# A change to a kernel

A Trainium2 kernel in raw Bass. Each change is traced through the code before it is run; then its result is given, and at the end why.

## The inputs

From the reference program:

~~~python
kernel_name = 'mk_gnn_resnorm_d4_gnn_r32_d0b686'
~~~

The reference program's inputs, by name, type and shape:

~~~text
x: float32 [3125, 256]
src: int32 [50000]
dst: int32 [50000]
edge_attr_3: float32 [50000, 3]
edge_weight: float32 [50000]
L0_gnn_weight: float32 [512, 256]
L0_gnn_bias: float32 [256]
L1_gnn_W: float32 [256, 256]
L1_gnn_a_src: float32 [8, 32]
L1_gnn_a_dst: float32 [8, 32]
L1_gnn_edge_W: float32 [256, 3]
L1_gnn_edge_b: float32 [256]
L1_gnn_bias: float32 [256]
L2_gnn_W_gcn: float32 [256, 64]
L2_gnn_b_gcn: float32 [64]
L2_gnn_g0: float32 [64]
L2_gnn_beta0: float32 [64]
L2_gnn_W1: float32 [64, 256]
L2_gnn_a_src1: float32 [4, 64]
L2_gnn_a_dst1: float32 [4, 64]
L2_gnn_b1: float32 [256]
L2_gnn_g1: float32 [256]
L2_gnn_beta1: float32 [256]
L2_gnn_W2: float32 [256, 256]
L2_gnn_a_src2: float32 [4, 64]
L2_gnn_a_dst2: float32 [4, 64]
L2_gnn_b2: float32 [256]
L2_gnn_g2: float32 [256]
L2_gnn_beta2: float32 [256]
L3_gnn_l0_w1: float32 [256, 256]
L3_gnn_l0_b1: float32 [256]
L3_gnn_l0_g1: float32 [256]
L3_gnn_l0_be1: float32 [256]
L3_gnn_l0_w2: float32 [256, 256]
L3_gnn_l0_b2: float32 [256]
L3_gnn_l0_g2: float32 [256]
L3_gnn_l0_be2: float32 [256]
L3_gnn_l1_w1: float32 [256, 256]
L3_gnn_l1_b1: float32 [256]
L3_gnn_l1_g1: float32 [256]
L3_gnn_l1_be1: float32 [256]
L3_gnn_l1_w2: float32 [256, 256]
L3_gnn_l1_b2: float32 [256]
L3_gnn_l1_g2: float32 [256]
L3_gnn_l1_be2: float32 [256]
L3_gnn_l2_w1: float32 [256, 256]
L3_gnn_l2_b1: float32 [256]
L3_gnn_l2_g1: float32 [256]
L3_gnn_l2_be1: float32 [256]
L3_gnn_l2_w2: float32 [256, 256]
L3_gnn_l2_b2: float32 [256]
~~~

## The kernel

This version passes the check below. Parts that the changes do not touch are left out, as marked.

~~~python
from contextlib import ExitStack
import concourse.bass as bass
from concourse import mybir
P = 128
N = 3125
NT = 25
NP = NT * P
E = 50000
ET = 392
EB, EQ = 4, 98
S = ET + NT - 1
SB, SQ = 4, 104
UN, HU = 16, 8
AU = 32
RING = 4
CW = 512
NC = 7
SEQ = [NC - 1] + list(range(NC - 1))
CARRY = NC * CW - ET + 1
PAD_ROW = CARRY - 1
# ... lines 21 to 23 left out
AROW = NT * CW
ACELLS = NC * P * AROW
EDGES_T = (E + P - 1) // P
D = 256
GW = 272
# ... lines 29 to 32 left out
L0U, L0H = 16, 4
L0N = L0U // L0H
L0IT = S // L0U
L0K = S // L0H
QU = 4
# ... lines 38 to 43 left out
I32 = mybir.dt.int32
# ... lines 45 to 47 left out
AX = mybir.AxisListType
ROWS = ["L0_gnn_bias", "L1_gnn_a_src", "L1_gnn_a_dst", "L1_gnn_bias", "L2_gnn_a_src1", "L2_gnn_a_dst1", "L2_gnn_b1",
        "L2_gnn_a_src2", "L2_gnn_a_dst2", "L2_gnn_b2", "L3_gnn_l2_b2", "L2_gnn_b_gcn"]
COLS = ["L2_gnn_g1", "L2_gnn_beta1", "L2_gnn_g2", "L2_gnn_beta2"] + [
    f"L3_gnn_l{l}_{v}" for l in range(3) for v in ("b1", "g1", "be1", "b2", "g2", "be2") if l < 2 or v in ("b1", "g1", "be1")
] + ["L2_gnn_g0", "L2_gnn_beta0"]
def build(nc, a):
    with ExitStack() as ctx:
        def sb(name, shape, dt=F32):
            return ctx.enter_context(nc.sbuf_tensor(name, shape, dt))
# ... lines 58 to 61 left out
        shared_sb = sb("shared_sb", [P, UN * GW + 2 * NP])
        slots = shared_sb[:, 0:AU * GW].rearrange("p (u w) -> p u w", u=AU)
        cols = shared_sb[:, UN * GW:UN * GW + 2 * NP].rearrange("p (c n) -> p c n", c=2)
# ... lines 65 to 70 left out
        alpha = score_sb[:, NT * GW:NT * GW + S * 8].rearrange("p (s h) -> p s h", s=S)
        peak = score_sb[:, NT * GW + S * 8:NT * GW + 2 * S * 8].rearrange("p (s h) -> p s h", s=S)
# ... lines 73 to 79 stand in the diff
        ew_x = sb("ew_x", [P, S])
        drel = sb("drel", [P, S])
# ... lines 82 to 87 left out
        carry_ok = sb("carry_ok", [8, S + 1])
        through_f = sb("through_f", [8, S])
        through_r = sb("through_r", [8, S])
        iota = sb("iota", [P, CW])
        iota_p = sb("iota_p", [P, 1])
        iota_m = sb("iota_m", [P, 1])
        ident = sb("ident", [P, P])
        before = sb("before", [P, P])
        ones = sb("ones", [P, P])
        idx_a = sb("idx_a", [P, AU], I32)
# ... lines 98 to 100 left out
        weights = sb("weights", [P, 4, GW])
        rows = sb("rows", [P, len(ROWS), D])
        vecs = sb("vecs", [P, len(COLS), 2])
        stats = sb("stats", [P, NT, 8])
        mv = sb("mv", [P, NT, 2])
        bnst = sb("bnst", [P, 2, len(BN_CHUNKS), 6])
        bnmv = sb("bnmv", [P, 2, 2])
# ... lines 108 to 115 stand in the diff
        flat_s = shared_sb[:, 0:UN * GW]
        flat_o = onehot[:, :, :].rearrange("p u w -> p (u w)")
# ... lines 118 to 127 left out
        flat_a = accum[:, :, :].rearrange("p t w -> p (t w)")
# ... lines 129 to 142 left out
        srow_i = flat_h[0:SQ, 2048:2560].rearrange("p (b e) -> p b e", b=SB).bitcast(I32)
        attr_g = flat_h[0:SQ, 2560:4608].rearrange("p (b e) -> p b e", b=SB)
# ... lines 145 to 150 stand in the diff
        wide0 = flat_a[:, 2048:2560].bitcast(BF16).rearrange("p (h e) -> p h e", h=2)
        hot_t0 = flat_o[:, 0:1024].rearrange("p (h e) -> p h e", h=2)
# ... lines 153 to 156 left out
        cnt = l0[:, 5632:5632 + L0H]
        l0d = l0[:, 5640:5640 + L0H]
# ... lines 159 to 165 stand in the diff
        adj_d, adj_s, adj_c, adj_p, adj_n = [edge_rows(j).bitcast(I32) for j in range(5)]
        adj_row, adj_m, adj_t = edge_rows(5), edge_rows(6), edge_rows(7)
        prev_i = flat_k[0:EQ, 8 * EB * P:8 * EB * P + EB].bitcast(I32)
# ... lines 169 to 177 stand in the diff
        src_ht = small[:, :, :].rearrange("p t h -> p (t h)").rearrange("p (h t) -> p h t", h=8)
# ... lines 179 to 191 left out
        ps = ctx.enter_context(nc.psum_tensor("ps", [P, 8, 512], F32))
        table = [dram(f"table{k}", (NP, D)) for k in range(3)]
        t_adj = dram("t_adj", (ACELLS, 1), BF16)
        t_key = dram("t_key", (S, P))
# ... lines 196 to 204 left out
        idx_ready = sem("idx_ready")
        msg_ready = sem("msg_ready")
        oh_ready = sem("oh_ready")
        step_mm = sem("step_mm")
# ... lines 209 to 213 left out
        key_in = [sem(f"key_in{h}") for h in range(2)]
# ... lines 215 to 249 left out
        def done(name):
            if name not in stage:
                stage[name] = (sem("s_" + name), 0)
            return stage[name][0]
        def count(name, n):
            return done(name), stage[name][1] + n
# ... lines 256 to 270 left out
        def _(sp):
# ... lines 272 to 282 stand in the diff
            last_dst = a["dst2"].rearrange("(b q) e -> q b e", b=EB)[:, :, P - 1:P]
            put(prev_i[1:EQ, :].unsqueeze(2), last_dst[0:EQ - 1], done("ld_adj"), allow_slow_non_contiguous=True)
            put(prev_i[0:1, 1:EB].unsqueeze(2), last_dst[EQ - 1:EQ, 0:EB - 1], done("ld_adj"), allow_slow_non_contiguous=True)
            first = NP - CARRY
# ... lines 287 to 292 stand in the diff
                    put(t_neigh[k][c * P:(c + 1) * P, :], flat_a[:, 6400:6400 + D], done("zero_tab"))
# ... lines 294 to 301 left out
            sp.wait_ge(*count("pre", 1))
# ... lines 303 to 311 stand in the diff
                    sp.dma_start(wide_src[:, h, :], on_each(t_src, i * L0U + q * L0H, L0H)).then_inc(src_in[h], 16)
            for k in range(NACC):
                sp.wait_ge(*count("l0_scat_all", 1))
                if k >= 2:
# ... lines 316 to 324 stand in the diff
            sp.wait_ge(*count("l0_mm", NT))
            put(weights[:, 0:2, 0:D], a["L1_gnn_W"].rearrange("(c p) n -> p c n", p=P), done("ld_w1"))
            def put_table(k):
# ... lines 328 to 336 stand in the diff
                        sp.wait_ge(*count("hot_s", n + 1))
                        sp.sem_inc(done("sp_go"), 1)
                        if k > 0:
                            sp.wait_ge(*count("hot_t", n - S // QU + 1))
                            sp.sem_inc(done("sp_go"), 1)
# ... lines 342 to 350 stand in the diff
                                             t_attr.rearrange("s (r e) -> r s e", r=12)[:, bass.ds(i * UN + q * QU, QU), :]
# ... lines 352 to 386 left out
            put(a["out"][0:whole * P, :].rearrange("(t p) d -> p t d", p=P), resid[:, 0:whole, :], done("out"))
            put(a["out"][whole * P:N, :], resid[0:N - whole * P, whole, :], done("out"))
# ... lines 389 to 401 stand in the diff
                pool.indirect_dma_start(key_i[:, b, :], None, a["dst2"], at).then_inc(done("key_rows"), 16)
# ... lines 403 to 405 left out
            pool.sem_inc(done("hot_s"), UN // QU)
            pool.sem_inc(done("hot_t"), UN // QU)
            def l0_scatter(k, q, first=False):
                pool.wait_ge(*count("l0_evac", k + 3))
                pool.wait_ge(*count("l0_sidx", k + 1))
                for u in range(L0H):
                    if not first:
                        pool.wait_ge(scat[u], 16 * k)
                    pool.sem_inc(done("l0_prev" if u == L0H - 1 else "pool_go"), 1)
                    pool.indirect_dma_start(t_neigh[u], bass.IndirectOffsetOnAxis(ap=idx_b[:, q * L0H + u:q * L0H + u + 1], axis=0),
                                            msg[:, q * L0H + u, :], None, compute_op=ALU.add).then_inc(scat[u], 16)
# ... lines 417 to 424 left out
            for u in range(L0H):
                pool.wait_ge(scat[u], 16 * L0K)
            pool.sem_inc(done("l0_scat_all"), 1)
            def one_hots(k):
                with pool.Fori(0, S // UN) as i:
                    for q in range(UN // QU):
                        n = 4 * (S // UN) * k + 4 * i + q
                        pool.wait_ge(wide_in[q], 32 * ((S // UN) * k + i + 1))
                        pool.wait_ge(*count("dst_mm", n + 1))
# ... lines 434 to 444 stand in the diff
                pool.wait_ge(*ready)
                for i, n in enumerate(SEQ):
                    if i >= 2:
                        pool.wait_ge(*count("agg_mm_" + name, i - 1))
                    pool.sem_inc(done("pool_go"), 1)
                    for k in range(CT):
                        last = pool.tensor_scalar(ends_at[:, i % 2, k, :], iota[:, :], carry_d[:, n, k:k + 1], None, ALU.is_equal)
# ... lines 452 to 457 stand in the diff
                        pool.sem_inc(done("pool_go"), 1)
                        for u in range(h * HU, h * HU + HU):
                            pool.indirect_dma_start(slots[:, u, 0:w], None, tab,
                                                    bass.IndirectOffsetOnAxis(ap=idx_a[:, u:u + 1], axis=0)).then_inc(gath[h], 16)
# ... lines 462 to 470 left out
        def _(pe):
            pe.sem_inc(step_mm, AU)
# ... lines 473 to 489 left out
            pe.wait_ge(*count("step_mask", EB))
# ... lines 491 to 493 left out
            for o in range(SB):
                for b in range(EB):
# ... lines 496 to 501 stand in the diff
                for b in range(SB):
                    mm = pe.transpose(ps[:, 2 + n, b * SQ:(b + 1) * SQ], t[:, b, :], ident[0:SQ, 0:SQ])
# ... lines 504 to 508 left out
            def l0_x(k, h):
                at = tiles_of(k * L0H, L0H)
                pe.wait_ge(*count("l0_hot", k + 3))
                pe.wait_ge(*count("l0_msg", k + 1))
# ... lines 513 to 516 left out
            def l0_sums(k, h):
                pe.wait_ge(*count("l0_eq", k + 3))
                pe.wait_ge(*count("l0_msg", k + 3))
                pe.wait_ge(*count("l0_evac", k + 1))
# ... lines 521 to 530 left out
            with pe.Fori(0, L0IT - 1) as i:
                for q in range(L0N):
                    l0_quarter(L0N * i + q, q)
# ... lines 534 to 549 stand in the diff
                n0 = t * P
# ... lines 551 to 569 left out
            def look_up(k, H):
                pe.wait_ge(*count(f"scores{k}", 1))
                ahead = 2 if k == 0 else 1
                with pe.Fori(0, S // UN) as i:
                    at = tiles_of(i * UN, UN)
                    for q in range(UN // QU):
# ... lines 576 to 593 left out
                        if k > 0:
                            pe.wait_ge(*count("hot_t", n - S // QU + 1 + UN // QU))
                        pe.wait_ge(*count("dst_used", n + ahead))
                        for j in range(QU):
                            hot = (hot_t if k == 0 else hot_b)[:, q % 2, 1, j * P:(j + 1) * P]
                            if k == 0:
                                mm = pe.matmul(ps[:, 4 + j, 0:GW], hot, hrows[:, bass.ds(at[q * QU + j], 1), :], start=True, stop=True)
# ... lines 601 to 611 stand in the diff
                pe.wait_ge(*count(f"lrelu{k}", 1))
# ... lines 613 to 778 left out
        def _(act):
# ... lines 780 to 798 stand in the diff
                    act.activation(dst[0:p, 0:c, t * P:(t + 1) * P], ps[0:p, bank + t % 4, 0:c * P].rearrange("p (c n) -> p c n", c=c),
                                   ACT.Copy).then_inc(done(name + "_ev"), 1)
# ... lines 801 to 804 left out
            def rows_out(name, w, scale=None):
                for t in range(NT):
                    act.wait_ge(*count(name + "_mm", t + 1))
                    act.activation(hrows[:, t, 0:w], ps[:, 4 + t % 4, 0:w], ACT.Copy,
                                   scale=1.0 if scale is None else scale(t)).then_inc(done(name + "_ev"), 1)
            def encoded():
                with act.Fori(0, S // UN) as i:
                    for q in range(UN // QU):
                        n = 4 * i + q
                        act.wait_ge(wide_in[q], 32 * (i + 1))
                        act.wait_ge(*count("dst_mm", n + 1))
# ... lines 816 to 834 stand in the diff
                        act.wait_ge(wide_in[q], 32 * ((S // UN) * k + i + 1))
                        act.wait_ge(*count("src_mm", n + 1))
# ... lines 837 to 848 stand in the diff
                        act.wait_ge(*ready(t))
                        act.activation(p0(t), src(t), ACT.Copy).then_inc(done("p0_" + name), 1)
                    if t > 0:
                        act.wait_ge(*count("rest_" + name, t))
                        act.activation(p1(t - 1), rest(t - 1), ACT.Copy).then_inc(done("p1_" + name), 1)
            def weights_of(k, H):
                for h in range(H):
                    act.wait_ge(*count(f"peak_t{k}", h + 1))
                    act.activation(peak[:, :, h], ps[:, h % 4, 0:S], ACT.Copy).then_inc(done(f"peak_ev{k}"), 1)
                act.wait_ge(*count(f"alpha_sub{k}", 1))
                act.activation(alpha[:, :, 0:H], alpha[:, :, 0:H], ACT.Exp).then_inc(done(f"exp{k}"), 1)
            turned("l0n", NT, P, 2, neigh_t)
# ... lines 861 to 868 stand in the diff
            root("ln1")
# ... lines 870 to 880 left out
            act.activation(cols[0:64, 0, :], cols[0:64, 0, :], ACT.Identity, bias=bnsc[0:64, 0, 1:2],
                           scale=bnsc[0:64, 0, 0:1]).then_inc(done("gat_in1"), 1)
# ... lines 883 to 888 stand in the diff
                act.activation(small[:, :, 0:4], small[:, :, 0:4], ACT.Exp).then_inc(done(f"self_w{k}"), 1)
# ... lines 890 to 895 left out
            def biased(name, dst, bias):
                n = 0
                for n0, w in NODE_CHUNKS:
                    for m in range(DC):
                        act.wait_ge(*count(name, n + 1))
                        act.activation(dst[:, m, n0:n0 + w], ps[:, 4 + n % 4, 0:w], ACT.Identity,
                                       bias=vec(bias, m)).then_inc(done(name + "_ev"), 1)
# ... lines 903 to 928 left out
        def _(dve):
            chain = [0]
            def link(ins):
                chain[0] += 1
# ... lines 933 to 939 stand in the diff
            link(dve.tensor_scalar(ident[:, :], iota[:, 0:P], iota_p[:, :], None, ALU.is_equal))
# ... lines 941 to 945 left out
            for b in range(EB):
                link(dve.tensor_scalar(te_last[:, b:b + 1], te_last[:, b:b + 1], iota_p[0:EQ, :], float(EQ * b + 1), ALU.add, ALU.add))
                dve.tensor_scalar(mask_t[:, b, :], iota[0:EQ, 0:S], te_last[:, b:b + 1], None, ALU.is_ge).then_inc(done("step_mask"), 1)
            dve.wait_ge(*count("te_ps", 1))
            dve.tensor_copy(te_i[:, :], ps[0:SQ, 1, 0:SB]).then_inc(done("te"), 1)
            link(dve.tensor_tensor(tn_i[:, :], iota[:, 0:S], ps[:, 0, 0:S], ALU.subtract))
# ... lines 952 to 957 stand in the diff
            link(dve.tensor_copy(srow, srow_i))
# ... lines 959 to 964 left out
            dve.tensor_copy(edge_keys[:, 1, :, :], key[:, :, P - 1:P].to_broadcast([SQ, SB, 8])).then_inc(done("keys"), 1)
# ... lines 966 to 994 left out
            link(dve.tensor_copy(ew_x[:, :], ps[:, 3, 0:S]))
# ... lines 996 to 1007 stand in the diff
            dve.tensor_scalar(trash_p, iota_p[:, :], float(TRASH), None, ALU.add).then_inc(done("pre"), 1)
            dve.wait_ge(*count("pre", 1))
            def l0_hot(k, h):
                dve.wait_ge(wide0_in[h], 8 * (k - h) + 16)
                dve.wait_ge(*count("l0_x", k + 1))
                dve.tensor_scalar(hot_t0[:, h, :], wide0[:, h, :], iota_p[:, :], None, ALU.is_equal).then_inc(done("l0_hot"), 1)
            def l0_quarter(k, q, last=False):
                h = q % 2
                half = slice(h * L0H, h * L0H + L0H)
                now = bass.ds(k * L0H, L0H)
# ... lines 1018 to 1021 left out
                dve.tensor_tensor(eq[:, half, :], wide_src[:, h, :].rearrange("p (u e) -> p u e", u=L0H),
                                  src_xf[:, now].unsqueeze(2).to_broadcast([P, L0H, P]), ALU.is_equal).then_inc(done("l0_eq"), 1)
# ... lines 1024 to 1028 left out
                msgs.then_inc(done("l0_msg"), 1)
                dve.wait_ge(*count("l0_eq", k + 3))
                v = tmp[:, 0:L0H * P].rearrange("p (u e) -> p u e", u=L0H)
                dve.tensor_tensor(v, eq[:, half, :], before[:, :].unsqueeze(1).to_broadcast([P, L0H, P]), ALU.mult).then_inc(done("l0_dv"), 1)
                dve.wait_ge(*count("l0_dv", 4 * k + 1))
                dve.tensor_reduce(cnt, v, AX.X, ALU.add).then_inc(done("l0_dv"), 1)
                dve.tensor_scalar(l0d, src_xf[:, now], -1.0, trash_p, ALU.mult, ALU.add).then_inc(done("l0_dv"), 1)
                dve.wait_ge(*count("l0_dv", 4 * k + 3))
                dve.scalar_tensor_tensor(l0m, cnt, 1.0, l0d, ALU.min, ALU.mult).then_inc(done("l0_dv"), 1)
# ... lines 1038 to 1077 stand in the diff
                if k == 1:
                    dve.wait_ge(*count("ld_neigh0", 16))
# ... lines 1080 to 1083 left out
            dve.wait_ge(*count("ld_rows", 16))
# ... lines 1085 to 1133 left out
            def edge_scores(k, H):
                quarters = UN // QU
                per = quarters + 1
                first = per * (S // UN) * k
                with dve.Fori(0, S // UN) as i:
                    dve.tensor_tensor(lo_hot, iota[:, 0:NT].unsqueeze(1).to_broadcast([P, UN, NT]),
                                      src_lo[:, bass.ds(i * UN, UN)].unsqueeze(2).to_broadcast([P, UN, NT]), ALU.is_equal).then_inc(done("sc_dv"), 1)
                    dve.wait_ge(*count("sc_dv", first + per * i + 1))
                    for q in range(quarters):
                        n = 4 * (S // UN) * k + 4 * i + q
                        now = bass.ds(i * UN + q * QU, QU)
                        hot = lo_hot[:, q * QU:(q + 1) * QU, :].unsqueeze(2).to_broadcast([P, QU, H, NT])
                        mix1, mix2 = mixed1[:, q % 2], mixed2[:, q % 2]
                        if q >= 2:
                            dve.wait_ge(*count("sc_dv", first + per * i + q))
                        dve.wait_ge(*count("src_mm", n + 3))
                        if k == 0:
                            for b in range(2):
                                last = dve.tensor_tensor(mix1[:, 2 * b:2 * b + 2, :, 0:NT],
                                                         ps[:, b, 0:2 * NT * H].rearrange("p (u h t) -> p u h t", u=2, h=H),
                                                         hot[:, 2 * b:2 * b + 2], ALU.mult)
# ... lines 1155 to 1162 stand in the diff
                            last.then_inc(done("dst_used"), 1)
                            dve.wait_ge(*count("src_used", n + 3))
                            dve.wait_ge(*count("dst_used", n + 3))
                            dve.tensor_reduce(alpha[:, now, :], mix1, AX.X, ALU.add).then_inc(done("sc_dv"), 1)
                        else:
                            dve.tensor_tensor(mix2[:, :, :, 0:NT], ps[:, q % 2, 0:QU * NT * H].rearrange("p (u h t) -> p u h t", u=QU, h=H),
                                              hot, ALU.mult).then_inc(done("src_used"), 1)
# ... lines 1170 to 1172 left out
                            dve.tensor_reduce(peak[:, now, 4:8], d4[:, :, 4:8, :], AX.X, ALU.add).then_inc(done("dst_used"), 1)
                            dve.wait_ge(*count("src_used", n + 3))
                            dve.wait_ge(*count("dst_used", n + 3))
                            dve.tensor_reduce(alpha[:, now, 0:4], mix2, AX.X, ALU.add).then_inc(done("sc_dv"), 1)
                dve.wait_ge(*count("sc_dv", first + per * (S // UN)))
            def softmax(k, H):
# ... lines 1179 to 1215 left out
                dve.tensor_tensor(al, al, peak[:, :, 0:H], ALU.subtract).then_inc(done(f"alpha_sub{k}"), 1)
# ... lines 1217 to 1223 stand in the diff
                link(dve.tensor_copy(columns, iota[:, 0:P]))
                def prepare(i, h):
                    half, pair = slice(h * HU, h * HU + HU), slice(h % 2 * HU, h % 2 * HU + HU)
                    now = bass.ds(i * AU + h * HU, HU)
                    dve.wait_ge(step_mm, S * g + AU * i + HU * h + HU + AU - UN)
# ... lines 1229 to 1233 left out
                    dve.tensor_tensor(onehot[:, pair, :], columns.unsqueeze(1).to_broadcast([P, HU, P]),
                                      drel[:, now].unsqueeze(2).to_broadcast([P, HU, P]), ALU.is_equal).then_inc(oh_ready, 1)
                    dve.wait_ge(w_ready, (S // HU) * g + 4 * i + h + 1)
                    dve.wait_ge(gath[h], gath_base(g) + 16 * HU * i + 16 * HU)
# ... lines 1238 to 1240 left out
                def add(i, h):
                    dve.load(tn_regs, tn_i[0:1, bass.ds(i * AU + h * HU, HU)])
                    for u in range(HU):
# ... lines 1244 to 1247 left out
                        to = accum[:, bass.ds(at, 1), 0:w]
# ... lines 1249 to 1363 left out
                dve.sem_inc(done("gat_in2" if k == 1 else "elu2"), 1)
# ... lines 1365 to 1369 left out
            for l in range(3):
# ... lines 1371 to 1376 left out
                for i, n in enumerate(SEQ):
                    w = P if i == 0 else CW
                    to = accum_t[:, :, n * CW:n * CW + w]
# ... lines 1380 to 1395 left out
def kernel(**inputs):
# ... lines 1397 to 1413 left out
    for b in range(3):
        arrays["attr_w"][32 * b:32 * b + 12] = np.tile(np.concatenate([v["L1_gnn_edge_W"].T, v["L1_gnn_edge_b"][None]], 0), (3, 1))
# ... lines 1416 to 1419 left out
    rows = np.zeros((len(ROWS), D), np.float32)
# ... lines 1421 to 1423 left out
    vecs = np.zeros((P, len(COLS), 2), np.float32)
# ... lines 1425 to 1437 left out
~~~

## The check

Each version is built for the chip and then run in the instruction-level simulator with its race detector on. The run must end, and the outputs must be finite and agree with the reference within bounds. A version can fail by a data race, a semaphore race, a deadlock, NaN or inf, wrong values, a read of memory that it has not written, or a refusal by the build. The simulator fills memory that was never written with NaN and refuses most reads of bytes that still belong to an earlier tile.

## Change 1, to the kernel above

~~~diff
--- before.py
+++ after.py
@@ -73,7 +73,6 @@
         counts = sb("counts", [P, S], BF16)
         carry_d = sb("carry_d", [P, NC, CT])
         carry_i = sb("carry_i", [P, CT], I32)
-        ones_b = sb("ones_b", [P, 2], BF16)
         src_x = sb("src_x", [P, S], I32)
         src_xf = sb("src_xf", [P, S])
         src_lo = sb("src_lo", [P, S])
@@ -108,8 +107,8 @@
         bnsc = sb("bnsc", [P, 2, 4])
         attr_w = sb("attr_w", [AK, D])
         attr_wb = sb("attr_wb", [AK, D], BF16)
-        carry = sb("carry", [8, S + 2])
-        carry2 = sb("carry2", [8, S])
+        adj_x = sb("adj_x", [P, S], I32)
+        adj_nf = sb("adj_nf", [P, S])
         carry_c = sb("carry_c", [SQ, SB, 8])
         te_last_i = sb("te_last_i", [EQ, EB, 1], I32)
         te_last = sb("te_last", [EQ, EB])
@@ -145,6 +144,8 @@
         attr_b = flat_a[0:SQ, 3072:3072 + SB * 6 * P].bitcast(BF16).rearrange("p (b m e) -> p b m e", b=SB, m=3)
         mask_t = flat_h[0:EQ, 4608:4608 + EB * S].rearrange("p (b s) -> p b s", b=EB)
         tmp = flat_a[:, 0:2048]
+        first_keys, last_keys = flat_a[0:8, 1536:1536 + S], flat_a[0:8, 1952:1952 + S]
+        carry, carry2 = flat_a[0:8, 4352:4352 + S + 2], flat_a[0:8, 4800:4800 + S]
         edge_keys = flat_h[0:SQ, 6272:6272 + 2 * SB * 8].rearrange("p (n b e) -> p n b e", n=2, b=SB)
         neigh_t = flat_h[:, 0:2 * NP].rearrange("p (c n) -> p c n", c=2)
         l0 = resid[:, :, :].rearrange("p t d -> p (t d)")
@@ -159,7 +160,6 @@
         l0m = l0[:, 5648:5648 + L0H]
         trash_p = l0[:, 5656:5657]
         pre4 = l0[:, 5660:5664]
-        adj_x, adj_nf = src_xf[:, :].bitcast(I32), ew_x
         flat_k = score_sb[:, NT * GW:NT * GW + 2 * S * 8]
         def edge_rows(j):
             return flat_k[0:EQ, j * EB * P:(j + 1) * EB * P].rearrange("p (b e) -> p b e", b=EB)
@@ -169,9 +169,9 @@
         prev_f = flat_k[0:EQ, 8 * EB * P + EB:8 * EB * P + 2 * EB]
         carry_j = flat_k[0:EQ, 8 * EB * P + 2 * EB:8 * EB * P + 3 * EB]
         no_key = flat_k[0:S - ET, 9 * EB * P:9 * EB * P + P]
-        wide_key = shared_sb[:, 4608:4608 + 2 * QU * P].rearrange("p (h e) -> p h e", h=2)
-        key_gap = shared_sb[:, 5632:5632 + QU * P]
-        key_eq = shared_sb[:, 6144:6144 + QU * P].bitcast(BF16).rearrange("p (h e) -> p h e", h=2)
+        wide_key = shared_sb[:, 2176:2176 + 2 * L0H * P].rearrange("p (h e) -> p h e", h=2)
+        key_gap = shared_sb[:, 3200:3200 + L0H * P]
+        key_eq = shared_sb[:, 3712:3712 + L0H * P].bitcast(BF16).rearrange("p (h e) -> p h e", h=2)
         ring = {"gcn": shared_sb[:, 0:HOLD * GRP * CW // 2].bitcast(BF16).rearrange("p (r c w) -> p r c w", r=HOLD, c=GRP),
                 "gin": score_sb[:, 0:HOLD * GRP * CW // 2].bitcast(BF16).rearrange("p (r c w) -> p r c w", r=HOLD, c=GRP)}
         ends_at = onehot[:, :, :].rearrange("p u w -> p (u w)").bitcast(BF16).rearrange("p (r k w) -> p r k w", r=2, k=CT)
@@ -272,11 +272,6 @@
             def put(dst, src, s, **how):
                 sp.dma_start(dst, src, **how).then_inc(s, 16)
             put(te_last_i[:, :, :], a["dst2"].rearrange("(b q) e -> q b e", b=EB)[:, :, P - 1:P], done("ld_last"), allow_slow_non_contiguous=True)
-            put(rows[:, :, :], a["rows"], done("ld_rows"))
-            put(vecs[:, :, :], a["vecs"], done("ld_vecs"))
-            put(attr_w[:, :], a["attr_w"], done("ld_attrw"))
-            put(weights[:, :, 0:D], a["L0_gnn_weight"].rearrange("(c p) n -> p c n", p=P), done("ld_w0"))
-            put(cols[:, :, :], a["x_cols"].rearrange("(c p) n -> p c n", p=P), done("ld_x"))
             put(adj_d, a["dst2"].rearrange("(b q) e -> q b e", b=EB), done("ld_adj"))
             put(adj_s, a["src2"].rearrange("(b q) e -> q b e", b=EB), done("ld_adj"))
             sp.wait_ge(*count("carry_set", 1))
@@ -287,6 +282,14 @@
             put(carry_i[P - first + 1:P, 0:1], a["dst2"][0:first - 1, P - 1:P], done("ld_adj"), allow_slow_non_contiguous=True)
             put(carry_i[:, 1:CT].unsqueeze(2), a["dst2"][first - 1:first - 1 + (CT - 1) * P, P - 1:P].rearrange("(k p) e -> p k e", p=P),
                 done("ld_adj"), allow_slow_non_contiguous=True)
+            put(rows[:, :, :], a["rows"], done("ld_rows"))
+            put(vecs[:, :, :], a["vecs"], done("ld_vecs"))
+            put(attr_w[:, :], a["attr_w"], done("ld_attrw"))
+            put(weights[:, :, 0:D], a["L0_gnn_weight"].rearrange("(c p) n -> p c n", p=P), done("ld_w0"))
+            put(cols[:, :, :], a["x_cols"].rearrange("(c p) n -> p c n", p=P), done("ld_x"))
+            sp.wait_ge(*count("adj_rows", 1))
+            put(t_key[0:ET, :].rearrange("(b q) e -> q b e", b=EB), adj_t, done("key_out"))
+            put(t_key[ET:S, :], no_key, done("key_out"))
             sp.wait_ge(*count("zeroed", 1))
             for k in range(NACC):
                 for c in range((NP + P) // P):
@@ -303,9 +306,13 @@
             put(hrows[:, :, 0:D], a["x_pad"].rearrange("(t p) d -> p t d", p=P), done("ld_xh"))
             def on_each(t, first, n):
                 return t[bass.ds(first, n), :].rearrange("s e -> (s e)").unsqueeze(0).to_broadcast([P, n * P])
+            sp.wait_ge(*count("key_out", 32))
             with sp.Fori(0, L0IT) as i:
                 for q in range(L0N):
                     k, h = L0N * i + q, q % 2
+                    sp.wait_ge(*count("key_used", k + 1))
+                    sp.sem_inc(done("sp_go"), 1)
+                    sp.dma_start(wide_key[:, h, :], on_each(t_key, i * L0U + q * L0H, L0H)).then_inc(key_in[h], 16)
                     sp.wait_ge(*count("l0_hot", k + 1))
                     sp.wait_ge(*count("l0_eq", k + 1))
                     sp.dma_start(wide0[:, h, :], on_each(t_drel, i * L0U + q * L0H, L0H)).then_inc(wide0_in[h], 16)
@@ -316,9 +323,6 @@
                     sp.wait_ge(*count("l0_summed", k - 1))
                 into = [flat_a[:, 0:NT * D], flat_h[:, 0:NT * D]][min(k, 1)] if k < 2 else flat_h[:, 0:NT * D]
                 put(into.rearrange("p (t d) -> p t d", t=NT), t_neigh[k][0:NP, :].rearrange("(t p) d -> p t d", p=P), done(f"ld_neigh{k}"))
-            sp.wait_ge(*count("adj_rows", 1))
-            put(t_key[0:ET, :].rearrange("(b q) e -> q b e", b=EB), adj_t, done("key_out"))
-            put(t_key[ET:S, :], no_key, done("key_out"))
             for name, n in (("l0_pre", L0K + 2), ("l0_msg", L0K + 2), ("l0_sidx", L0K)):
                 sp.wait_ge(*count(name, n))
             put(resid[:, :, :], a["x_pad"].rearrange("(t p) d -> p t d", p=P), done("ld_xrow"))
@@ -328,9 +332,7 @@
                 sp.wait_ge(*count(["l1_ev", "gat1_ev", "gat2_ev"][k], NT))
                 put(table[k].rearrange("(t p) d -> p t d", p=P), hrows[:, :, 0:D], done(f"table{k}"))
             def score_rows(k):
-                sp.wait_ge(*count(f"scores{k}", 1))
-                if k == 0:
-                    sp.wait_ge(*count("key_out", 32))
+                sp.wait_ge(*(count("l0n_ev", NT), count("gcnt_ev", NT), count("gat_in2", 1))[k])
                 with sp.Fori(0, S // UN) as i:
                     for q in range(UN // QU):
                         n = 4 * (S // UN) * k + 4 * i + q
@@ -342,9 +344,7 @@
                         for j, t in enumerate((t_hi, t_drel)):
                             sp.dma_start(wide[:, q, j, :], on_each(t, i * UN + q * QU, QU)).then_inc(wide_in[q], 16)
                         if k == 0:
-                            sp.wait_ge(*count("key_used", 4 * i + q + 1))
-                            sp.sem_inc(done("sp_go"), 1)
-                            sp.dma_start(wide_key[:, q % 2, :], on_each(t_key, i * UN + q * QU, QU)).then_inc(key_in[q % 2], 16)
+                            sp.wait_ge(*count("scores0", 1))
                             sp.wait_ge(*count("enc_free", 4 * i + q + 1))
                             for b in range(3):
                                 sp.dma_start(attr_c[32 * b:32 * b + 12, q % 2, :, :],
@@ -389,13 +389,12 @@
             sp.wait_ge(*count("out", 32))
         @block.gpsimd
         def _(pool):
+            pool.memset(carry_i[:, :], -100000)
+            pool.memset(prev_i, -1).then_inc(done("carry_set"), 1)
             pool.memset(flat_a[:, 6400:6400 + D], 0.0).then_inc(done("zeroed"), 1)
             pool.iota(iota[:, :], [[1, CW]], 0, 0, allow_small_or_imprecise_dtypes=True).then_inc(done("iota"), 1)
             pool.iota(iota_p[:, :], [[0, 1]], 0, 1, allow_small_or_imprecise_dtypes=True).then_inc(done("iota"), 1)
             pool.memset(ones[:, :], 1.0).then_inc(done("iota"), 1)
-            pool.memset(ones_b[:, :], 1.0).then_inc(done("ones_b"), 1)
-            pool.memset(carry_i[:, :], -100000)
-            pool.memset(prev_i, -1).then_inc(done("carry_set"), 1)
             pool.wait_ge(*count("te", 1))
             for b in range(SB):
                 at = bass.IndirectOffsetOnAxis(ap=te_i[:, b:b + 1], axis=0)
@@ -434,11 +433,10 @@
                         pool.sem_inc(done("pool_go"), 1)
                         pool.tensor_scalar(hot_b[:, q % 2, 1, :], wide[:, q, 1, :], iota_p[:, :], None, ALU.is_equal).then_inc(done("hot_t"), 1)
             def adjacency():
-                pool.wait_ge(*count("adj_zero", 16 * NC))
+                pool.wait_ge(*count("adj_zero", 16 * NT))
+                pool.wait_ge(*count("counted", L0K + 2))
+                pool.sem_inc(done("pool_go"), 1)
                 for j in range(EDGES_T):
-                    if j % UN == 0:
-                        pool.wait_ge(*count("counted", j // UN + 1))
-                        pool.sem_inc(done("pool_go"), 1)
                     pool.indirect_dma_start(t_adj, bass.IndirectOffsetOnAxis(ap=adj_x[:, j:j + 1], axis=0), counts[:, j:j + 1],
                                             None).then_inc(adj_scat, 16)
             def carry_ends(name, ready):
@@ -452,6 +450,7 @@
                     last.then_inc(done("ends_" + name), 1)
             def gathers(g, tab, w, ready, n):
                 pool.wait_ge(*count(ready, n))
+                pool.wait_ge(*count("sc_dv", (UN // QU + 1) * (S // UN) * (g + 1)))
                 with pool.Fori(0, S // AU) as i:
                     for h in range(AU // HU):
                         pool.wait_ge(idx_ready, (S // HU) * g + 4 * i + h + 1)
@@ -496,6 +495,10 @@
                     mm = pe.matmul(ps[0:SQ, 1, o:o + 1], mask_t[:, b, o * SQ:(o + 1) * SQ], ones[0:EQ, 0:1],
                                    start=(b == 0), stop=(b == EB - 1))
             mm.then_inc(done("te_ps"), 1)
+            pe.wait_ge(*count("adj_rows", 1))
+            for b in range(EB):
+                mm = pe.transpose(ps[:, 7, b * EQ:(b + 1) * EQ], adj_t[:, b, :], ident[0:EQ, 0:EQ])
+            mm.then_inc(done("adj_tp"), 1)
             pe.wait_ge(*count("keys", 1))
             pe.wait_ge(*count("ew_rows", 16 * SB))
             for n, t in enumerate((srow, ew_g, drow)):
@@ -534,16 +537,11 @@
             for q in range(L0N):
                 l0_quarter(L0K - L0N + q, q if q < L0N - 1 else L0N + 1)
             pe.wait_ge(*count("l0_evac", L0K + 2))
-            pe.wait_ge(*count("adj_rows", 1))
-            for b in range(EB):
-                mm = pe.transpose(ps[:, 7, b * EQ:(b + 1) * EQ], adj_t[:, b, :], ident[0:EQ, 0:EQ])
-            mm.then_inc(done("adj_tp"), 1)
             pe.wait_ge(*count("l0_summed", NACC - 1))
             turn("l0n", NT, D, P, lambda t, c: flat_a[:, t * D + c * P:t * D + c * P + P], 0)
             pe.wait_ge(*count("l0n_ev", NT))
             pe.wait_ge(*count("ld_x", 16))
             pe.wait_ge(*count("ld_w0", 16))
-            pe.wait_ge(*count("adj_ev", 1))
             for t in range(NT):
                 if t >= 4:
                     pe.wait_ge(*count("l0_ev", t - 3))
@@ -601,11 +599,6 @@
                             else:
                                 mm = pe.matmul(ps[:, 2 + q % 2, 24 * j:24 * j + 24], hot, dst_b[:, bass.ds(at[q * QU + j], 1), :, :],
                                                start=True, stop=True)
-                        if k == 0:
-                            pe.wait_ge(*count("key_eq", 4 * i + q + 1))
-                            for j in range(QU):
-                                to = GW + q * QU + j
-                                mm = pe.matmul(ps[:, 4, to:to + 1], key_eq[:, q % 2, j * P:(j + 1) * P], ones_b[:, 0:1], start=True, stop=True)
                         mm.then_inc(done("dst_mm"), 1)
                 pe.wait_ge(*count("dst_used", 4 * (S // UN) * (k + 1) + 2))
             def max_segments(k, H):
@@ -780,19 +773,30 @@
             act.sem_inc(done("l0_evac"), 2)
             act.sem_inc(done("enc_done"), 2)
             act.wait_ge(*count("pre", 1))
-            with act.Fori(0, L0IT) as i:
-                for q in range(L0N):
-                    k, h = L0N * i + q, q % 2
+            def l0_evac(i, q):
+                k, h = L0N * i + q, q % 2
+                act.wait_ge(key_in[h], 8 * (k - h) + 16)
+                for j in range(L0H):
+                    last = act.activation(key_gap[:, j * P:(j + 1) * P], wide_key[:, h, j * P:(j + 1) * P], ACT.Abs,
+                                          bias=adj_nf[:, bass.ds(i * L0U + q * L0H + j, 1)])
+                last.then_inc(done("key_used"), 1)
+                act.wait_ge(*count("key_used", k + 3))
+                act.wait_ge(*count("counted", k + 1))
+                act.activation(key_eq[:, h, :], key_gap, ACT.Relu, bias=ones[:, 0:1], scale=-1.0).then_inc(done("key_eq"), 1)
+                if True:
                     act.wait_ge(*count("l0_pre", k + 3))
                     act.wait_ge(*count("l0_prev", k + 1))
                     act.activation(msg[:, q * L0H:q * L0H + L0H, :].rearrange("p u d -> p (u d)"),
                                    ps[:, 4 + 2 * h:6 + 2 * h, :].rearrange("p b d -> p (b d)"), ACT.Copy).then_inc(done("l0_evac"), 1)
-            for n in range(NC):
-                if n == 0:
-                    act.wait_ge(*count("zeroed", 1))
-                    act.wait_ge(*count("l0_scat_all", 1))
-                act.dma_start(t_adj.rearrange("(n p c w) o -> n p c (w o)", n=NC, p=P, c=NT)[n],
-                              flat_a[:, 6400:6400 + CW // 2].bitcast(BF16).unsqueeze(1).to_broadcast([P, NT, CW])).then_inc(done("adj_zero"), 16)
+            act.wait_ge(*count("zeroed", 1))
+            nothing = flat_a[:, 6400:6400 + CW // 2].bitcast(BF16).unsqueeze(1).to_broadcast([P, NC, CW])
+            by_source = t_adj.rearrange("(n p c w) o -> p n c (w o)", n=NC, p=P, c=NT)
+            with act.Fori(0, NT) as i:
+                act.dma_start(by_source[:, :, bass.ds(i, 1), :].rearrange("p n c w -> p n (c w)"), nothing).then_inc(done("adj_zero"), 16)
+                for q in range(L0N):
+                    l0_evac(i, q)
+            for q in range(L0N):
+                l0_evac(L0IT - 1, q)
             def turned(name, n_tiles, p, c, dst, bank=0):
                 for t in range(n_tiles):
                     act.wait_ge(*count(name + "_tp", t + 1))
@@ -816,19 +820,11 @@
                         act.activation(apart[:, :, :], wide[:, q, :, :], ACT.Abs, bias=iota_m[:, :]).then_inc(done("apart"), 1)
                         act.wait_ge(*count("apart", n + 1))
                         act.activation(hot_t[:, q % 2, :, :], apart[:, :, :], ACT.Relu, bias=ones[:, 0:1], scale=-1.0).then_inc(done("hot_s"), 1)
-                        act.wait_ge(key_in[q % 2], 16 * (2 * i + q // 2 + 1))
-                        for j in range(QU):
-                            last = act.activation(key_gap[:, j * P:(j + 1) * P], wide_key[:, q % 2, j * P:(j + 1) * P], ACT.Abs,
-                                                  bias=adj_nf[:, bass.ds(i * UN + q * QU + j, 1)])
-                        last.then_inc(done("key_used"), 1)
-                        act.wait_ge(*count("key_used", n + 3))
-                        act.activation(key_eq[:, q % 2, :], key_gap, ACT.Relu, bias=ones[:, 0:1], scale=-1.0).then_inc(done("key_eq"), 1)
                         act.wait_ge(*count("dst_used", 4 * i + q + 1))
                         act.wait_ge(*count("enc_free", 4 * i + q + 3))
                         act.activation(enc[:, q * QU:q * QU + QU, :], ps[:, 2:4, :].rearrange("p b (j d) -> p (b j) d", j=2),
                                        ACT.Relu).then_inc(done("enc_done"), 1)
             def src_one_hots(k):
-                act.wait_ge(*count(f"scores{k}", 1))
                 with act.Fori(0, S // UN) as i:
                     for q in range(UN // QU):
                         n = 4 * (S // UN) * k + 4 * i + q
@@ -837,12 +833,16 @@
                         act.activation(apart[:, q % 2, :], wide[:, q, 0, :], ACT.Abs, bias=iota_m[:, :]).then_inc(done("apart"), 1)
                         act.wait_ge(*count("apart", 4 * (S // UN) * k + 4 * i + q + 1))
                         act.activation(hot_b[:, q % 2, 0, :], apart[:, q % 2, :], ACT.Relu, bias=ones[:, 0:1], scale=-1.0).then_inc(done("hot_s"), 1)
+            def index(g, i, h):
+                act.wait_ge(step_mm, S * g + AU * i + HU * h + HU)
+                act.activation(idx_a[:, h * HU:h * HU + HU], src_x[:, bass.ds(i * AU + h * HU, HU)], ACT.Copy).then_inc(idx_ready, 1)
+            def first_indices(g):
+                for h in range(AU // HU):
+                    index(g, 0, h)
             def indices(g):
-                with act.Fori(0, S // AU) as i:
+                with act.Fori(1, S // AU) as i:
                     for h in range(AU // HU):
-                        act.wait_ge(step_mm, S * g + AU * i + HU * h + HU)
-                        act.activation(idx_a[:, h * HU:h * HU + HU], src_x[:, bass.ds(i * AU + h * HU, HU)],
-                                       ACT.Copy).then_inc(idx_ready, 1)
+                        index(g, i, h)
             def split(name, n, src, p0, rest, p1, ready):
                 for t in range(n + 1):
                     if t < n:
@@ -861,8 +861,8 @@
             root("ln0")
             turned("x1", NT, P, 2, cols)
             rows_out("l1", GW)
-            act.wait_ge(*count("scores0", 1))
             encoded()
+            first_indices(0)
             weights_of(0, 8)
             indices(0)
             root("deg")
@@ -883,6 +883,7 @@
             for k in (1, 2):
                 rows_out(f"gat{k}", GW)
                 src_one_hots(k)
+                first_indices(k)
                 weights_of(k, 4)
                 indices(k)
                 act.wait_ge(*count(f"self_sub{k}", 1))
@@ -933,7 +934,7 @@
                 ins.then_inc(dv, 1)
                 dve.wait_ge(dv, chain[0])
             dve.sem_inc(step_acc, RING)
-            for name, n in (("src_used", 2), ("dst_used", 2), ("l0_eq", 2), ("l0_msg", 2), ("l0_hot", 2), ("key_used", 2)):
+            for name, n in (("src_used", 2), ("dst_used", 2), ("l0_eq", 2), ("l0_msg", 2), ("l0_hot", 2), ("key_used", 2), ("counted", 2)):
                 dve.sem_inc(done(name), n)
             tn_regs = [dve.alloc_register(f"tn{u}") for u in range(HU)]
             dve.wait_ge(*count("iota", 3))
@@ -952,6 +953,34 @@
             for b in range(SB):
                 link(dve.tensor_scalar(pre4[0:SQ, b:b + 1], ps[0:SQ, 1, b:b + 1], iota_p[0:SQ, :], float(-SQ * b), ALU.subtract, ALU.add))
             link(dve.tensor_scalar(pre4[0:SQ, :], pre4[0:SQ, :], float(P), None, ALU.mult))
+            dve.wait_ge(*count("ld_adj", 16 * 6))
+            link(dve.tensor_copy(prev_f, prev_i))
+            link(dve.tensor_copy(adj_row, adj_d))
+            for b in range(EB):
+                link(dve.tensor_scalar(carry_j[:, b:b + 1], iota_p[0:EQ, :], float(CARRY + EQ * b), None, ALU.add))
+                last = dve.tensor_scalar(adj_m[:, b, :], adj_row[:, b, :], prev_f[:, b:b + 1], None, ALU.is_equal)
+            link(last)
+            link(dve.tensor_scalar(adj_row, adj_row, float(PAD_ROW), None, ALU.min))
+            for b in range(EB):
+                last = dve.scalar_tensor_tensor(adj_t[:, b, :], adj_row[:, b, :], carry_j[:, b:b + 1], adj_m[:, b, :], ALU.subtract, ALU.mult)
+            link(last)
+            link(dve.tensor_tensor(adj_row, adj_row, adj_t, ALU.subtract))
+            link(dve.tensor_copy(adj_d, adj_row))
+            link(dve.tensor_scalar(adj_n, adj_d, 9, None, ALU.logical_shift_right))
+            link(dve.tensor_scalar(adj_p, adj_s, P - 1, None, ALU.bitwise_and))
+            link(dve.tensor_scalar(adj_c, adj_s, 7, None, ALU.logical_shift_right))
+            link(dve.scalar_tensor_tensor(adj_row, adj_c, float(CW), adj_row, ALU.mult, ALU.add))
+            link(dve.scalar_tensor_tensor(adj_row, adj_p, float(AROW), adj_row, ALU.mult, ALU.add))
+            link(dve.memset(no_key, -1.0))
+            dve.scalar_tensor_tensor(adj_t, adj_n, float(P * AROW - CW), adj_row, ALU.mult, ALU.add).then_inc(done("adj_rows"), 1)
+            link(dve.tensor_copy(carry_d[:, 0, :], carry_i[:, :]))
+            for n in range(1, NC):
+                last = dve.tensor_scalar(carry_d[:, n, :], carry_d[:, 0, :], float(-CW * n), None, ALU.add)
+            link(dve.memset(adj_nf[:, ET:S], 0.0))
+            dve.wait_ge(*count("adj_tp", 1))
+            dve.tensor_copy(adj_x[:, 0:ET], ps[:, 7, 0:ET])
+            dve.tensor_scalar(adj_nf[:, 0:ET], ps[:, 7, 0:ET], -1.0, None, ALU.mult).then_inc(done("adj_ev"), 1)
+            dve.wait_ge(*count("adj_ev", 1))
             dve.wait_ge(*count("key_rows", 16 * SB))
             dve.wait_ge(*count("src_rows", 16 * SB))
             link(dve.tensor_copy(key, key_i))
@@ -996,12 +1025,12 @@
             link(dve.tensor_scalar(lo_i, src_x[:, :], 7, None, ALU.logical_shift_right))
             link(dve.tensor_copy(src_lo[:, :], lo_i))
             link(dve.tensor_copy(drel[:, :], ps[:, 4, 0:S]))
-            link(dve.tensor_copy(carry[:, 0:S], ps[0:8, 5, 0:S]))
-            link(dve.tensor_tensor(carry2[:, :], carry[:, 0:S], ps[0:8, 6, 0:S], ALU.is_equal))
+            link(dve.tensor_copy(first_keys, ps[0:8, 5, 0:S]))
+            link(dve.tensor_tensor(last_keys, first_keys, ps[0:8, 6, 0:S], ALU.is_equal))
             link(dve.memset(carry_ok[:, :], 0.0))
-            link(dve.tensor_tensor(carry_ok[:, 1:S], carry[:, 1:S], ps[0:8, 6, 0:S - 1], ALU.is_equal))
-            link(dve.tensor_tensor(through_f[:, :], carry_ok[:, 0:S], carry2[:, :], ALU.mult))
-            link(dve.tensor_tensor(through_r[:, :], carry_ok[:, 1:S + 1], carry2[:, :], ALU.mult))
+            link(dve.tensor_tensor(carry_ok[:, 1:S], first_keys[:, 1:S], ps[0:8, 6, 0:S - 1], ALU.is_equal))
+            link(dve.tensor_tensor(through_f[:, :], carry_ok[:, 0:S], last_keys, ALU.mult))
+            link(dve.tensor_tensor(through_r[:, :], carry_ok[:, 1:S + 1], last_keys, ALU.mult))
             barrier_of(carry_ok[:, :])
             barrier_of(through_f[:, :])
             barrier_of(through_r[:, :])
@@ -1038,40 +1067,14 @@
                 dve.wait_ge(*count("l0_dv", 4 * k + 4))
                 dve.wait_ge(*count("l0_prev", k + 1))
                 dve.tensor_tensor(idx_b[:, q * L0H:q * L0H + L0H], l0m, src_xf[:, now], ALU.add).then_inc(done("l0_sidx"), 1)
+                dve.wait_ge(*count("key_eq", k + 1))
+                dve.tensor_reduce(counts[:, now], key_eq[:, h, :].rearrange("p (u e) -> p u e", u=L0H), AX.X, ALU.add).then_inc(done("counted"), 1)
             l0_hot(0, 0)
             with dve.Fori(0, L0IT - 1) as i:
                 for q in range(L0N):
                     l0_quarter(L0N * i + q, q)
             for q in range(L0N):
                 l0_quarter(L0K - L0N + q, q, last=(q == L0N - 1))
-            dve.wait_ge(*count("ld_adj", 16 * 6))
-            link(dve.tensor_copy(prev_f, prev_i))
-            link(dve.tensor_copy(adj_row, adj_d))
-            for b in range(EB):
-                link(dve.tensor_scalar(carry_j[:, b:b + 1], iota_p[0:EQ, :], float(CARRY + EQ * b), None, ALU.add))
-                last = dve.tensor_scalar(adj_m[:, b, :], adj_row[:, b, :], prev_f[:, b:b + 1], None, ALU.is_equal)
-            link(last)
-            link(dve.tensor_scalar(adj_row, adj_row, float(PAD_ROW), None, ALU.min))
-            for b in range(EB):
-                last = dve.scalar_tensor_tensor(adj_t[:, b, :], adj_row[:, b, :], carry_j[:, b:b + 1], adj_m[:, b, :], ALU.subtract, ALU.mult)
-            link(last)
-            link(dve.tensor_tensor(adj_row, adj_row, adj_t, ALU.subtract))
-            link(dve.tensor_copy(adj_d, adj_row))
-            link(dve.tensor_scalar(adj_n, adj_d, 9, None, ALU.logical_shift_right))
-            link(dve.tensor_scalar(adj_p, adj_s, P - 1, None, ALU.bitwise_and))
-            link(dve.tensor_scalar(adj_c, adj_s, 7, None, ALU.logical_shift_right))
-            link(dve.scalar_tensor_tensor(adj_row, adj_c, float(CW), adj_row, ALU.mult, ALU.add))
-            link(dve.scalar_tensor_tensor(adj_row, adj_p, float(AROW), adj_row, ALU.mult, ALU.add))
-            link(dve.memset(no_key, -1.0))
-            dve.scalar_tensor_tensor(adj_t, adj_n, float(P * AROW - CW), adj_row, ALU.mult, ALU.add).then_inc(done("adj_rows"), 1)
-            link(dve.tensor_copy(carry_d[:, 0, :], carry_i[:, :]))
-            for n in range(1, NC):
-                last = dve.tensor_scalar(carry_d[:, n, :], carry_d[:, 0, :], float(-CW * n), None, ALU.add)
-            link(dve.memset(adj_nf[:, ET:S], 0.0))
-            dve.wait_ge(*count("adj_tp", 1))
-            dve.tensor_copy(adj_x[:, 0:ET], ps[:, 7, 0:ET])
-            dve.tensor_scalar(adj_nf[:, 0:ET], ps[:, 7, 0:ET], -1.0, None, ALU.mult).then_inc(done("adj_ev"), 1)
-            dve.wait_ge(*count("adj_ev", 1))
             sums = flat_a[:, 0:NT * D]
             for k in range(1, NACC):
                 dve.wait_ge(*count(f"ld_neigh{k}", 16))
@@ -1155,8 +1158,6 @@
                             last.then_inc(done("src_used"), 1)
                             dve.wait_ge(*count("enc_done", 4 * i + q + 3))
                             dve.wait_ge(*count("dst_mm", n + 3))
-                            if q == quarters - 1:
-                                dve.tensor_copy(counts[:, bass.ds(i * UN, UN)], ps[:, 4, GW:GW + UN]).then_inc(done("counted"), 1)
                             dve.tensor_copy(mix1[:, :, :, NT + 32:NT + 33], ps[:, 4:8, D + 8:D + 16].unsqueeze(3))
                             last = dve.tensor_tensor(mix1[:, :, :, NT:NT + 32], enc[:, q * QU:q * QU + QU, :].rearrange("p u (h d) -> p u h d", h=8),
                                                      ps[:, 4:8, 0:D].rearrange("p u (h d) -> p u h d", h=8), ALU.mult)
@@ -1217,7 +1218,7 @@
                 dve.wait_ge(*count(f"exp{k}", 1))
                 if H == 4:
                     link(dve.tensor_tensor(peak[:, :, 4:8], al, peak[:, :, 0:4], ALU.mult))
-                dve.wait_ge(*count("adj_zero", 16 * NC))
+                dve.wait_ge(*count("adj_zero", 16 * NT))
                 link(dve.memset(accum[:, :, :], 0.0))
             def add_up(g, w, H):
                 columns = ps[:, 7, 0:P]
~~~

### Trace

1. Hunks in order.
   - `ones_b` goes. `carry`, `carry2` lose their own tensors, and `adj_x`, `adj_nf` gain them ([P, S], S = 392+25-1 = 416).
   - `first_keys`, `last_keys`, `carry`, `carry2` become views of `flat_a`.
   - `wide_key`, `key_gap`, `key_eq` move within `shared_sb`.
   - SP: the row, vector and weight loads move later; the `t_key` store moves before the zeroing; `t_key` loads move into the L0 loop; `score_rows` starts on other counts.
   - Pool: memsets are reordered, `adjacency` waits once, `gathers` gains an `sc_dv` wait.
   - PE: `adj_tp` transposes move early; the counting matmuls go.
   - ACT: `l0_evac` does the key work; `adj_zero` is 25 DMAs; `first_indices` is split off.
   - DVE: the adjacency block moves early; `counted` comes from a reduce; `adj_zero` waits for 16*NT.

2. Space. Removed per partition: `ones_b` 4 B, `carry` 1672 B, `carry2` 1664 B. Added: 2×1664 = 3328 B. The net is -12 B, so space does not grow.

3. Key buffers in `shared_sb`, L0H*P = 512. `wide_key` covers 2176..3200, `key_gap` 3200..3712, and `key_eq` 3712..4224 in floats (512 floats = 1024 bf16 = 2×512). These are disjoint from each other. `shared_sb` is 16*272+2*3200 = 10752 wide; `cols` begins at 4352, so the views end below `cols`. The old `key_eq`, 6144..6656, lay inside `cols`; the new one does not, so the early `ld_x` load is not hit. Whether `wide_src` or other L0 views occupy 2176..4224 is on lines left out (118 to 165).

4. Semaphores of the key loop. L0K = 104, L0IT = 26, four quarters each. SP waits `key_used` >= k+1; DVE seeds 2. At k=0 and k=1 the seed is enough; at k=2 it needs 3, which ACT's quarter 0 gives. ACT waits `key_in[h]` >= 8*(k-h)+16: k=0 gives 16, k=2 gives 32, k=103, h=1 gives 832 = 16*52. Each half has one load in flight: the load for k+2 is issued only after `key_used` k+3, which follows ACT's read of k. That closes mixed increments.

5. `key_eq` writing: ACT waits `counted` >= k+1, seeded 2. Quarter k overwrites half h after DVE's reduce of k-2 (seed 2 + k-1 = k+1). DVE reads after `key_eq` >= k+1. `key_gap` at k+1 is overwritten by Abs after the Relu of k on the same engine, with no wait on `key_eq`. Is that a write-after-read race? Both run on ScalarE, which is strict FIFO, and both stream elements in ascending order; the later writer follows the earlier reader. The previous form had `key_used` n+3 followed by Relu and the next Abs in the same order, in code that passed, and the loop's wait for the next key data stands between. The four Abs instructions write apart, and the wait for k+3 follows the last, whose completion in FIFO order covers the rest.

6. Deadlock in the L0 loop? SP at k waits for `key_used` k+1, `l0_hot` k+1 and `l0_eq` k+1. ACT at k needs `counted` k+1 (DVE at k-2), `l0_pre` k+3 and `l0_prev` k+1. DVE at the end of quarter k waits `key_eq` k+1, which ACT increments in quarter k before waiting for `l0_pre`. ACT reaches quarter k after the evac of k-1, which needs `l0_pre` k+2 and `l0_prev` k. PE's `l0_sums` for k needs `l0_eq`, `l0_msg` and `l0_evac` k+1, i.e. the evac of k-2. Pool's scatter of k-1 needs `l0_evac` k+2, the evac of k-1, and `l0_sidx` k. DVE's `l0_sidx` k+1 comes before the new wait. Each of these needs points to an equal or earlier quarter, and DVE's new equal-quarter need (`key_eq` k) depends on ACT's k-1 evac, which depends on PE's sums of k-1 after DVE's `l0_msg` of k-1, already passed. `l0_hot(0, 0)` is hoisted; the call for k+1 is in an omitted line of `l0_quarter`. No cycle is visible.

7. ACT's `adj_zero` in a `Fori(0, 25)`: `by_source[:, :, ds(i,1), :]` is p n 1 w; the rearrange "p n c w -> p n (c w)" with c=1 yields [P,7,512], equal to `nothing`'s [P, NC, CW]. Strides n = P*AROW, p = AROW, c = CW: 25*7 covers everything. `l0_evac` runs for i in 0..24, then `L0IT - 1` = 25: 26 trips. The readers wait 16*25 = 400. Many DMAs share the semaphore, but the final full count is waited for, so all have landed.
   The source at flat_a 6400..6656 holds zeros. DVE's `memset(accum, 0.0)` waits for `adj_zero` 16*NT. `into` for k=0 is `flat_a[:, 0:NT*D]` = 0..6400, below it. `flat_a` is 25*272 = 6800 long.

8. The moved adjacency block. It uses `flat_k` in `score_sb` (offset 25*272 = 6800 and up; 2*416*8 = 6656 floats). `no_key` ends at 9*512+128 = 4736. `adj_t` is row 7: 3584..4096. `te_ps` comes first, and `iota` is met. The DVE waits `ld_adj` 96: `adj_d`, `adj_s`, two `prev_i` and two `carry_i` puts make 6. SP waits `carry_set`, now Pool's first work, before the `prev_i` puts. `iota` no longer precedes `carry_set`; nothing among those puts needs it.
   PE's transposes read `adj_t` after `adj_rows`, with `ident` written by DVE earlier. They go to bank 7, columns 0..392. The key/srow turns visible use banks 2+n, up to 4, and DVE reads 5 and 6. PE order is `te_ps`, then `adj_tp`, then `keys`; DVE order is `te`, adjacency, then `keys`. These agree.

9. SP order: the `t_key` store waits for `adj_rows` ahead of the `zeroed` work. Does DVE's path to `adj_rows` need anything SP issues later? It needs `ld_last` (the first put) and `ld_adj`, both issued earlier. Its other visible waits are `iota` and `te_ps`; omitted lines 959 to 964 come after. PE reaches `te_ps` after `step_mask`. It closes.
   Pool waits `te` 1, given by DVE before the block. The `ld_rows` moves only delay loads.

10. `carry` views. `first_keys` at 1536..1952 and `last_keys` at 1952..2368 of `flat_a[0:8]`; `wide0` is 2048..2560, `tmp` 0..2048. `last_keys` overlaps `wide0`, and `first_keys` overlaps `tmp`. Last reads: `through_r` from `last_keys`, linked, before `pre` 1. SP waits `pre` (line 302) before `wide0` loads. DVE writes `tmp` later. What of `attr_b`: 3072 + 4*6*128 = 6144, from partition 0:104? It overlaps `carry` at 4352..4770 and `carry2` at 4800..5216. `carry`'s remaining uses (later scans) are in omitted lines, so their timing cannot be set. `flat_a` is `accum`: the later `memset(accum)` and the segment maxima precede `add_up`, and `carry` used in `max_segments` during softmax comes before the memset. The neighbour load and the zeros source: into 0..6400 is read by `l0n` transposes long before scores.
   Can `carry` be live from early on? The early values now live in `first_keys`/`last_keys`, so the later names start fresh.

11. `src_xf`, `ew_x` lose their alias: `adj_x` was `src_xf`, `adj_nf` was `ew_x`. Both now have own bytes, needed because `src_xf` is read in L0. `adj_x` columns 392..416 unwritten: `EDGES_T` = 391, so `adjacency` reads j up to 390. `adj_nf` 392..416 is memset to 0. `key_gap` there is |-1 + 0| = 1, giving Relu(0) = 0. ACT reads `adj_nf` after `pre`, which follows the linked `adj_ev` wait.

12. `counted`: seeds 2 + 104 = L0K+2; Pool waits exactly that once, ordering all `counts` columns. `counts` is BF16, and `tensor_reduce` ADD from bf16 `key_eq` writes bf16. Would the low-precision accumulation check refuse it? The previous `counts` came from PSUM by `tensor_copy`; this one is a bf16-output add reduction. The visible bf16 reductions: `cnt` and `alpha` are of `l0`/score_sb dtype, F32 presumably. Whether DVE is under an allow-low-precision context is on omitted lines (e.g. around the `nc.Block`). The Trainium skill does not say that such an output is illegal; VectorE computes in fp32 internally, and counts up to 128 are exact in bf16.

13. `score_rows` now starts on `l0n_ev` for k=0. `wide` could share memory with buffers still used, but the rows wait `hot_s`, and `attr_c` loads still wait `scores0`. The bytes of `wide` are omitted. For k=1 the start is `gcnt_ev`, for k=2 `gat_in2`. ACT's `encoded` drops `scores0`, yet reads `wide` after `wide_in`. `enc` and `apart` positions are omitted; PE's attribute product needs `attr_c`, hence `scores0`. `first_indices(0)` writes `idx_a` before `weights_of`; Pool's added `sc_dv` wait, 5*26*(g+1) = 130*(g+1), equals DVE's `first + per*26`, so gathers into `slots` (which alias shared views) start after the score loops.
   `slots` spans `AU*GW` = 8704 and overlaps `cols`; the gathers also wait `ready` (`table0`).

14. Forecast. The riskiest visible access is the bf16 `counts` reduce; next are the earlier starts on `wide` and the `flat_a` views. The key loop closes with `count("counted", k + 1)` and `count("key_used", k + 1)`, and the zeroing with `16 * NT`. No printed line shows a fault, so the version is expected to pass, with residual risk in overlaps on omitted lines.

Verdict before the run: it passes the check (chance of passing: 66 in 100).

### Result

The version was refused by the build.

~~~text
ValueError: Not accumulating in float32! This might be a precision bug. Fix or silence `with nc.allow_low_precision(reason=...):`
  line 1436, in kernel: build(nc, aps)
  line 929, in build: @block.vector
  line 1075, in _: l0_quarter(L0N * i + q, q)
  line 1071, in l0_quarter: dve.tensor_reduce(counts[:, now], key_eq[:, h, :].rearrange("p (u e) -> p u e", u=L0H), AX.X, ALU.add).then_inc(done("counted"), 1)
~~~

## Trying a fix

Step 12 raised this question but left it open. The message refuses line 1071 in `l0_quarter`: `dve.tensor_reduce` adds 128 elements of `key_eq` into `counts[:, now]`, and `counts` is declared BF16. Change 1 added that reduce; the kernel before it filled `counts` from PSUM by `tensor_copy`. Exact small integers do not matter, because the build tests the output dtype. A repair can reduce into F32 and convert afterwards, with the converted values ordered before the scatter. `adj_nf` is F32 of shape [P, S], and ACT's last printed read of quarter k's columns precedes `key_eq` k + 1, on which DVE waits. Those columns can hold the sums, so no scratch is added and no quarter reuses another's columns. No other printed add reduction writes a tensor declared BF16.

~~~diff
--- before.py
+++ after.py
@@ -435,5 +435,5 @@
             def adjacency():
                 pool.wait_ge(*count("adj_zero", 16 * NT))
-                pool.wait_ge(*count("counted", L0K + 2))
+                pool.wait_ge(*count("counted", L0K + 3))
                 pool.sem_inc(done("pool_go"), 1)
                 for j in range(EDGES_T):
@@ -1069,5 +1069,5 @@
                 dve.tensor_tensor(idx_b[:, q * L0H:q * L0H + L0H], l0m, src_xf[:, now], ALU.add).then_inc(done("l0_sidx"), 1)
                 dve.wait_ge(*count("key_eq", k + 1))
-                dve.tensor_reduce(counts[:, now], key_eq[:, h, :].rearrange("p (u e) -> p u e", u=L0H), AX.X, ALU.add).then_inc(done("counted"), 1)
+                dve.tensor_reduce(adj_nf[:, now], key_eq[:, h, :].rearrange("p (u e) -> p u e", u=L0H), AX.X, ALU.add).then_inc(done("counted"), 1)
             l0_hot(0, 0)
             with dve.Fori(0, L0IT - 1) as i:
@@ -1076,4 +1076,6 @@
             for q in range(L0N):
                 l0_quarter(L0K - L0N + q, q, last=(q == L0N - 1))
+            dve.wait_ge(*count("counted", L0K + 2))
+            dve.tensor_copy(counts[:, :], adj_nf[:, :]).then_inc(done("counted"), 1)
             sums = flat_a[:, 0:NT * D]
             for k in range(1, NACC):
~~~

The reduce now writes F32, and one `tensor_copy` converts all 416 columns after `counted` reaches 106. Its own increment makes 107, the count on which Pool now waits, while ACT needs at most 104. ACT's reads of the overwritten columns end before `key_eq`, and no space is added. The remaining risk is a second fault that the refusal hid: an overlap of the moved key buffers, `wide` or the carry views on left-out lines, or a left-out reader of `adj_nf`. Chance of passing: 72 in 100.

The patched version failed with a data race.

~~~text
RaceCondition: Single-core race (core 0)
WRITE(shared_sb) without proper synchronization with prior op READ(shared_sb) which is Activation instruction #6, but this WRITE is only synchronized with Activation instructions through #5.
Prior Instruction I-11026 : ACT Activation wait:S[s_counted]>=R[Activation_tmp_11023] out=[dt.bfloat16@shared_sb_set+7424:[[21504, 128], [1, 512]]] in=[dt.float32@shared_sb_set+3200:[[10752, 128], [1, 512]], dt.float32@ones_set:[[128, 128], [1, 1]], -1, 0] func=ActivationFunctionType.Relu  update:S[s_key_eq]++1
Current Instruction I-11037 : ACT Activation out=[dt.float32@shared_sb_set+3200:[[10752, 128], [1, 128]]] in=[dt.float32@shared_sb_set+2688:[[10752, 128], [1, 128]], dt.float32@adj_nf_set:R[Activation_tmp_11035][[416, 128], [1, 1]], 1, 0] func=ActivationFunctionType.Abs 
~~~

### A second try, on top of the first

The refusal is gone; the build now passes and a race that it hid shows. Both instructions are ACT's: the Relu into `key_eq` reads `key_gap` at 3200 of `shared_sb`, and the next quarter's first Abs overwrites its first 128 elements. ACT is synchronized only through instruction #5, the last Abs, by `key_used` k + 3; the Relu is #6. Step 5 let this pass on queue order. In the old loop later waits lay between them; change 1 moved the pair without one. A wait for `key_eq` k + 1 after the Relu supplies the order on ACT itself. The reverse slip is likely in `encoded`: `apart` is single, its Relu into `hot_t` was covered by the removed `key_used` wait, and whether `enc_free` covers it rests on left-out lines. A wait for `hot_s`, past its seed of 4, closes that too.

~~~diff
--- before.py
+++ after.py
@@ -784,4 +784,5 @@
                 act.wait_ge(*count("counted", k + 1))
                 act.activation(key_eq[:, h, :], key_gap, ACT.Relu, bias=ones[:, 0:1], scale=-1.0).then_inc(done("key_eq"), 1)
+                act.wait_ge(*count("key_eq", k + 1))
                 if True:
                     act.wait_ge(*count("l0_pre", k + 3))
@@ -821,4 +822,5 @@
                         act.wait_ge(*count("apart", n + 1))
                         act.activation(hot_t[:, q % 2, :, :], apart[:, :, :], ACT.Relu, bias=ones[:, 0:1], scale=-1.0).then_inc(done("hot_s"), 1)
+                        act.wait_ge(*count("hot_s", n + 1 + UN // QU))
                         act.wait_ge(*count("dst_used", 4 * i + q + 1))
                         act.wait_ge(*count("enc_free", 4 * i + q + 3))
~~~

`key_eq` has no seed and one increment a quarter, so k + 1 means that this quarter's Relu has ended before the next Abs. `hot_s` has Pool's four seeds and one increment a quarter, so n + 5 covers quarter n. Both waits count ACT's own earlier work, and Pool's seeds come before its long loops, so no cycle arises. What remains is an overlap or a lost ordering further on, in `wide`, the carry views or left-out lines. Chance of passing: 70 in 100.

The patched version passed the check.

The run confirms the F32 sums, their late cast and both new waits together, in the simulator only; the patched version was not run on a chip. The patch cures both faults. ACT now waits for the Relu into `key_eq` and the Relu into `hot_t` to end before it goes on. The `hot_s` wait guesses at left-out lines, was not tested alone, and may be more order than needed. The second try's "moved the pair without one" is false: `l0_pre`, `l0_prev` and `key_in` waits stand between, but none covers that Relu.

## Why change 1 failed

The rule is the builder's: an add reduction whose output is not float32 is refused unless it stands under `nc.allow_low_precision`. Before the change `pe.matmul` made the sum in `ps`, an F32 tensor, and `dve.tensor_copy` only cast it.

The second fault has its own rule. Under the race detector, compute work on one engine that overwrites what an earlier compute instruction of it reads needs a wait that covers that instruction, or an explicit drain; queue order does not count as completion.

In the old `encoded`, each quarter issued the Abs into `apart` after the previous quarter's Relu on `key_gap`, then waited by `act.wait_ge(*count("apart", n + 1))` before the next Abs into `key_gap`. That wait on ACT's own later work covered the Relu. In `l0_evac` the last ACT increment waited for before the Abs came from an instruction ahead of the Relu.

On a chip. The build refuses this version, so no program exists and nothing reaches a chip.

The trace in hindsight. Step 12 went wrong. It asked the right question, "Would the low-precision accumulation check refuse it?", left it open, and leaned towards a pass on weak grounds. The check is the builder's, so VectorE's internal fp32 and exactness in bf16 settle nothing. It offered `cnt` and `alpha` as "visible bf16 reductions" while calling both "F32 presumably", so it named no precedent. No printed line opens `allow_low_precision`.

Step 14 named the reduce as the riskiest access and still forecast a pass. Its "No printed line shows a fault" is false: the diff prints both the reduce and the `key_gap` reuse. It left `key_gap` out of its risks.

Step 5 went wrong as well, and the first patched run showed it once the refusal was gone. It asked whether the next Abs races with the Relu, then took ScalarE's FIFO order for completion. "The loop's wait for the next key data" does not help either: that load is released by `key_used`, which the Abs instructions raise before the Relu. The comparison with the old order missed the `apart` wait between the two.

The counts in steps 4 and 7 hold.

To carry over. When a count moves from a matmul into F32 PSUM plus a copy to a `tensor_reduce` with add, check the declared dtype of the reduce's output: a BF16 destination is refused by the build unless low precision is explicitly allowed. When instructions leave a loop, also look for the waits around them that ordered the reuse of a single buffer on the same engine.
